# A change to a kernel

A Trainium2 kernel in raw Bass. Each change is traced through the code before it is run; then its result is given, and at the end why.

## The inputs

From the reference program:

~~~python
kernel_name = 'mk_prb_d1_jaxref_r8_5c19c8'
_drawn_inputs = setup_inputs
def setup_inputs(seed: int=0):
    np.random.seed(seed)
    _w = jnp.asarray
    def _L0_attn_setup():
        import jax, jax.numpy as jnp
        import numpy as np
        D_MODEL = 256
        N_HEADS = 16
        HEAD_DIM = D_MODEL // N_HEADS
        B, T = (2, 256)
        key = jax.random.key(seed)
        ks = jax.random.split(key, 9)
        s = 0.02
        x = jax.random.normal(ks[0], (B, T, D_MODEL), dtype=jnp.float32)
        Wq = jax.random.normal(ks[1], (N_HEADS, D_MODEL, HEAD_DIM), dtype=jnp.float32) * s
        bq = jax.random.normal(ks[2], (N_HEADS, HEAD_DIM), dtype=jnp.float32) * s
        Wk = jax.random.normal(ks[3], (N_HEADS, D_MODEL, HEAD_DIM), dtype=jnp.float32) * s
        bk = jax.random.normal(ks[4], (N_HEADS, HEAD_DIM), dtype=jnp.float32) * s
        Wv = jax.random.normal(ks[5], (N_HEADS, D_MODEL, HEAD_DIM), dtype=jnp.float32) * s
        bv = jax.random.normal(ks[6], (N_HEADS, HEAD_DIM), dtype=jnp.float32) * s
        Wo = jax.random.normal(ks[7], (D_MODEL, D_MODEL), dtype=jnp.float32) * s
        bo = jax.random.normal(ks[8], (D_MODEL,), dtype=jnp.float32) * s
        return {'x': x, 'Wq': Wq, 'bq': bq, 'Wk': Wk, 'bk': bk, 'Wv': Wv, 'bv': bv, 'Wo': Wo, 'bo': bo}
    _L0_attn_in = _L0_attn_setup()
    def _L0_ffn_setup():
        import jax, jax.numpy as jnp
        import numpy as np
        NUM_EXPERTS = 8
        TOP_K = 2
        HIDDEN = 256
        INTER = 256
        SWIGLU_LIMIT = 7.0
        BATCH, SEQ = (4, 256)
        key = jax.random.key(seed)
        k0, k1, k2, k3, k4 = jax.random.split(key, 5)
        x = jax.random.normal(k0, (BATCH, SEQ, HIDDEN), jnp.float32)
        Wr = jax.random.normal(k1, (HIDDEN, NUM_EXPERTS), jnp.float32) * 0.02
        Wg = jax.random.normal(k2, (NUM_EXPERTS, HIDDEN, INTER), jnp.float32) * 0.02
        Wu = jax.random.normal(k3, (NUM_EXPERTS, HIDDEN, INTER), jnp.float32) * 0.02
        Wd = jax.random.normal(k4, (NUM_EXPERTS, INTER, HIDDEN), jnp.float32) * 0.02
        return {'hidden_states': x, 'Wr': Wr, 'Wg': Wg, 'Wu': Wu, 'Wd': Wd}
    _L0_ffn_in = _L0_ffn_setup()
    _d = {'L0_attn_x': _L0_attn_in['x'], 'L0_attn_Wq': _L0_attn_in['Wq'], 'L0_attn_bq': _L0_attn_in['bq'], 'L0_attn_Wk': _L0_attn_in['Wk'], 'L0_attn_bk': _L0_attn_in['bk'], 'L0_attn_Wv': _L0_attn_in['Wv'], 'L0_attn_bv': _L0_attn_in['bv'], 'L0_attn_Wo': _L0_attn_in['Wo'], 'L0_attn_bo': _L0_attn_in['bo'], 'L0_ffn_Wr': _L0_ffn_in['Wr'], 'L0_ffn_Wg': _L0_ffn_in['Wg'], 'L0_ffn_Wu': _L0_ffn_in['Wu'], 'L0_ffn_Wd': _L0_ffn_in['Wd']}
    _x0 = _d['L0_attn_x']
    _d['L0_attn_x'] = jax.random.normal(jax.random.fold_in(jax.random.key(seed), 1), (2, 1024, 256), dtype=_x0.dtype)
    del _x0
    return _d
def setup_inputs(seed=0):
    import zlib
    import numpy as np
    out = dict(_drawn_inputs(seed))
    spreads = {}
    factors = {'L0_attn_Wq': 8.0,
     'L0_attn_bq': 8.0,
     'L0_attn_Wk': 8.0,
     'L0_attn_bk': 64.0,
     'L0_attn_Wv': 6.421,
     'L0_attn_bv': 8.0,
     'L0_attn_Wo': 5.035,
     'L0_attn_bo': 9.348,
     'L0_ffn_Wr': 5.46,
     'L0_ffn_Wg': 4.738,
     'L0_ffn_Wu': 4.684,
     'L0_ffn_Wd': 4.687}
    for name, (base, spread) in spreads.items():
        noise = np.random.default_rng([zlib.crc32(name.encode()), seed]).standard_normal(out[name].shape)
        drawn = base * np.exp(spread * noise) if base else spread * noise
        out[name] = jnp.asarray(drawn.astype(out[name].dtype))
    for name, factor in factors.items():
        out[name] = (out[name] * factor).astype(out[name].dtype)
    return out
~~~

## The kernel

This version passes the check below. Parts that the changes do not touch are left out, as marked.

~~~python
from contextlib import ExitStack
import concourse.bass as bass
import numpy as np
from concourse import mybir
F32 = mybir.dt.float32
BF16 = mybir.dt.bfloat16
I32 = mybir.dt.int32
U32 = mybir.dt.uint32
ALU = mybir.AluOpType
ACT = mybir.ActivationFunctionType
AX = mybir.AxisListType
P = 128
B, T, D = 2, 1024, 256
H, HD = 16, 16
E, F = 8, 256
N = B * T
NT = N // P
TB = T // P
DC = D // P
EPS = 1e-5
SCALE = HD ** -0.5
LIMIT = 7.0
NEG = -3.0e38
BANK = 512
UH = 4
G = H // UH
UNITS = B * G
PARTS = 3
RUNS = ((0, 0, 0, 3), (3 * HD, 1, 0, 2), (5 * HD, 2, 0, 1))
MAXROW = 6 * HD
KROWS = MAXROW + PARTS
SLOTS = 3
VW = HD + 1
VROW = H * VW + 32 - VW
STEPS = [(c, j) for c in range(T // BANK) for j in range((c + 1) * BANK // P)]
NS = len(STEPS)
CHUNKS = [(h, i, s) for h in range(UH) for i in range(TB) for s in range(i * P // BANK + 1)]
NCH = len(CHUNKS)
SPS = UH + 1
SCORE_RING, NAT_RING = 2, 3
LAST_UNIT = UH * NS * (UNITS - 1)
NCH_COLS = sum(min(P * (i + 1) - BANK * s, BANK) for _, i, s in CHUNKS)
STEP_COLS = 10000
TILE_GAP = 6
QKS = B * 2 * (H * HD // P) * (T // BANK)
ZS = 6
LATE = NT - 4
MAX_TILES = 2 * N // P + E - 1
PAD = 4 * N
CONSTS = 7
NAT_EARLY = 12
QK_GAP = 3
LIST_EARLY, LIST_TO = 4, 6 * SPS
EXPERTS_FROM, EXPERTS_TO = 9 * SPS + 3, 84 * SPS
SUM_FROM = EXPERTS_TO + 8
def step_span(n):
    c, j = STEPS[n]
    t0 = max(P * j, BANK * c)
    return t0, BANK * (c + 1) - t0
def diagonal(n):
    c, j = STEPS[n]
    return P * j >= BANK * c
DIAG = [sum(diagonal(m) for m in range(n)) for n in range(NS + 1)]
def qk_tile(k):
    return k // 8, k // 4 % 2, k % 2, k // 2 % 2
def stored(k, part):
    return part if qk_tile(k)[2] else PARTS - 1 - part
# ... lines 68 to 70 left out
        width = step_span(s // SPS % NS)[1]
# ... lines 72 to 81 left out
def score_bank(k):
    return k % (SCORE_RING + NAT_RING if k >= LAST_UNIT else SCORE_RING)
def make_plan():
    def qk(k):
        return [(kind, i) for i in (k, k + 1) for kind in ("qk_first", "qk")] + [("qk_lo", k), ("qk_lo", k + 1)]
# ... lines 87 to 101 left out
    def at(slot, *stages):
        beside[min(slot, last_slot - 1)].extend(stages)
# ... lines 104 to 118 left out
    for i in range(LIST_EARLY, NT):
        at((i - LIST_EARLY) * LIST_TO // (NT - LIST_EARLY), ("list", i))
    at(LIST_TO + 2, ("list_load",))
    at(LIST_TO + 6, ("token",))
    at(LIST_TO + 7, ("gather", 0), ("gather", 1))
    starts = tile_starts()
    for i, s in enumerate(starts):
        at(s, ("moe_x", i))
        if i + 2 < MAX_TILES:
            at(s, ("gather", i + 2))
        at(s + 2, ("moe_gu_first", i))
        at(s + 3, ("moe_gu", i))
        at(s + 4, ("moe_hid", i))
        at(s + 7, ("moe_h", i))
        at(s + 10, ("moe_y", i), ("scatter", i))
    taken = [s + i for s in starts for i in (2, 3)]
    for t in range(LATE):
        half_done = SPS * ((G * (t // TB) + G - 1) * NS + (6 if t % TB < 4 else NS + 2))
        s = half_done + t % 4 * (3 if t >= TB else 6)
        while s + 1 in taken:
# ... lines 139 to 146 left out
    naturals = [("nat", u, m) for u in range(1, UNITS) for m in range(NCH)]
    lead = NS - 2
    chunk_at = [(i - NAT_EARLY) * lead * SPS // (NCH - NAT_EARLY) if i < NCH else
                SPS * (lead + (i - NCH) // 4) + (i - NCH) % 4 for i in range(len(naturals))]
    chunks = [[] for _ in range(last_slot)]
    for s, stage in list(zip(chunk_at, naturals))[NAT_EARLY:]:
        chunks[s].append(stage)
    for g in range(NS * UNITS):
        u, n = divmod(g, NS)
        half = (u, 0) if n == 5 else (u - 1, 1) if n == 1 and u else None
        for q in range(SPS):
            slot = SPS * g + q
            plan += [("s", g, q)] if q < UH else [("pv", g - 1)] if g else []
            plan += chunks[slot]
            for _, unit, m in chunks[slot]:
                if m == NCH - 1:
                    plan += [("negate", unit)]
            if q == 1 and half:
                plan += [("y_t", *half), ("norm", *half)]
            plan += beside[slot]
            if q == 0 and n == NS - 2 and u + 1 < UNITS:
                plan += [("neg", u + 1)]
            if q == 0 and n == 0 and u and u + 2 < UNITS:
                plan += [("load", u + 2)]
            if g and n in (4, 0) and q == UH:
                plan += [("y_copy", (g - 1) // NS, 0 if n == 4 else 1)]
    last = UNITS - 1
    plan += [("pv", NS * UNITS - 1), ("y_copy", last, 1), ("y_t", last, 1), ("norm", last, 1)]
    plan += [("proj_t", LATE)]
    for t in range(LATE, NT):
        plan += ([("proj_t", t + 1)] if t + 1 < NT else []) + [("proj", t), ("out", t)]
    return plan
PLAN = make_plan()
# ... lines 180 to 190 left out
FILLS = [[st for st in PLAN if bank_of(st) == bank] for bank in range(2)]
FILL_AT = {st: (bank, n) for bank in range(2) for n, st in enumerate(FILLS[bank])}
def build(nc, x_d, wqk_d, wvr_d, bqk_d, bv_d, wo_d, bo_d, wgu_d, wd_d, out_d):
    with ExitStack() as ctx:
        def sb(name, shape, dt=F32):
            return ctx.enter_context(nc.sbuf_tensor(name, shape, dt))
        def sem(name):
            return ctx.enter_context(nc.semaphore(name))
        xn_d = nc.dram_tensor("xn_rows", [N, D], F32).ap()
        qk_d = nc.dram_tensor("qk_parts", [2, 2, PARTS, HD, H // 2, N], BF16).ap()
        slot_d = nc.dram_tensor("slot_values", [MAX_TILES * P, 1], I32).ap()
        z_d = nc.dram_tensor("expert_rows", [2 * N, D], F32).ap()
# ... lines 203 to 214 left out
        neghalf = sb("neghalf", [P, 4])
        stage = sb("stage", [P, 2, PARTS, T], BF16)
        resid = sb("resid", [P, 2, BANK])
        v = sb("v", [P, NT, VROW])
        packq = sb("packq", [P, SLOTS, UH, T], BF16)
        packk = sb("packk", [P, SLOTS, UH, T], BF16)
        probs = sb("probs", [P, 2, UH, BANK])
        xn = probs[:, :, :, :].rearrange("p a h n -> p (a h n)").rearrange("p (t d) -> p t d", d=D)
        maskrow = sb("maskrow", [P, BANK], BF16)
        mxa = sb("mxa", [P, 2, UH, TB])
        mxb = sb("mxb", [P, 2, UH, TB // 2])
        negm = sb("negm", [P, PARTS, UH, TB], BF16)
        negr = sb("negr", [P, UH, TB])
        negt = sb("negt", [P, P], BF16)
        yraw = sb("yraw", [P, BANK])
        rec = sb("rec", [P, 4, UH])
        y = sb("y", [P, TB, D])
# ... lines 232 to 234 left out
        lower = sb("lower", [P, P], BF16)
        ones = sb("ones", [P, P], BF16)
        iota8 = sb("iota8", [P, E])
        iota128 = sb("iota128", [P, NT])
# ... lines 239 to 252 left out
        tend = sb("tend", [P, E])
        one8 = sb("one8", [P, E])
        sbase = sb("sbase", [P, E])
        place = sb("place", [P, NT, E])
        prod = sb("prod", [P, 2, NT, E])
        posf = sb("posf", [P, 2, NT])
        posi = sb("posi", [P, 2, NT], I32)
        postile = sb("postile", [P, 2, NT], I32)
        posrow = sb("posrow", [P, 2, NT], I32)
        pos = sb("pos", [P, 2, NT], U32)
        below = sb("below", [P, MAX_TILES, E])
        eidf = sb("eidf", [P, MAX_TILES])
        eid = sb("eid", [P, MAX_TILES], I32)
        slots = sb("slots", [P, MAX_TILES], I32)
        clip = sb("clip", [P, MAX_TILES], I32)
        token = sb("token", [P, MAX_TILES], I32)
        wgu = sb("wgu", [P, E * DC * 2 * F])
        wd = xnt_moe[:, :, :].rearrange("p c n -> p (c n)")
        xg = sb("xg", [P, 2, D])
        xgt = sb("xgt", [P, 2, DC, P])
        tanh = sb("tanh", [P, 2, F])
        hid = sb("hid", [P, 2, F])
        hidt = sb("hidt", [P, 2, DC, P])
        yo = sb("yo", [P, 2, D])
        z = stage[:, :, :, :].rearrange("p a b t -> p (a b t)").bitcast(F32).rearrange("p (r k d) -> p r k d", k=2, d=D)
        ps_s = ctx.enter_context(nc.psum_tensor("ps_s", [P, SCORE_RING + NAT_RING, BANK], F32))
        ps_y = ctx.enter_context(nc.psum_tensor("ps_y", [P, BANK], F32))
        ps_w = ctx.enter_context(nc.psum_tensor("ps_w", [P, 2, BANK], F32))
        filled = [sem(f"filled{i}") for i in range(2)]
        freed = [sem(f"freed{i}") for i in range(2)]
        x_in = [sem(f"x_in{q}") for q in range(4)]
        wqk_in = sem("wqk_in")
        wvr_in = sem("wvr_in")
        wo_in = sem("wo_in")
        wgu_in = sem("wgu_in")
        wd_in = sem("wd_in")
        consts = sem("consts")
        const_step = sem("const_step")
        v_ones = sem("v_ones")
        ln_step = sem("ln_step")
        var_ready = sem("var_ready")
        rstd_ready = sem("rstd_ready")
        xn_ready = sem("xn_ready")
        xn_out = sem("xn_out")
        qk_hi = sem("qk_hi")
        qk_mid = sem("qk_mid")
        qk_lo = sem("qk_lo")
        qk_out = [sem(f"qk_out{i}") for i in range(2)]
        v_ready = sem("v_ready")
        bias_wide = sem("bias_wide")
        residual_ready = sem("residual_ready")
        pack_in = [sem(f"pack_in{i}") for i in range(SLOTS)]
        maxrow_zero = sem("maxrow_zero")
        nat_ready = sem("nat_ready")
        max_done = sem("max_done")
        neg_step = sem("neg_step")
        neg_cols = sem("neg_cols")
        neg_in = [sem(f"neg_in{i}") for i in range(SLOTS)]
        scores_ready = sem("scores_ready")
        probs_ready = sem("probs_ready")
        probs_masked = sem("probs_masked")
        pv_done = sem("pv_done")
        y_raw = sem("y_raw")
        rec_ready = sem("rec_ready")
        sum_step = sem("sum_step")
        route_step = sem("route_step")
        gate_logit = sem("gate_logit")
        gate_exp = sem("gate_exp")
        hots_ready = sem("hots_ready")
        pos_ready = sem("pos_ready")
        list_init = sem("list_init")
# ... lines 324 to 334 left out
        def wait_room(pe, stage):
            bank, n = FILL_AT[stage]
            if n:
                pe.wait_ge(freed[bank], n)
            return bank, filled[bank]
        def wait_filled(eng, stage):
            bank, n = FILL_AT[stage]
            eng.wait_ge(filled[bank], n + 1)
            return bank
        def wait_freed(eng, stage):
            bank, n = FILL_AT[stage]
            eng.wait_ge(freed[bank], n + 1)
        def walk(stages):
            for kind, *args in PLAN:
                if kind in stages:
                    stages[kind](*args)
        PACKS = 2 * len(RUNS)
        def span_rows(q):
            return slice(4 * q, 4 * q + 4)
        block = ctx.enter_context(nc.Block())
        @block.sync
        def _(sp):
            def store(w):
                b, grp, _, n = qk_tile(2 * w)
                sp.wait_ge(qk_hi, 2 * w + 2)
                sp.wait_ge(qk_mid, 2 * w + 2)
                sp.wait_ge(qk_lo, 2 * w + 2)
                for part in range(PARTS):
                    cols = slice(T * b + BANK * n, T * b + BANK * (n + 1))
                    sp.dma_start(qk_d[:, grp, part, :, :, cols].rearrange("o d h t -> (d h) o t"),
                                 stage[:, w % 2, part, :].rearrange("p (o t) -> p o t", o=2)).then_inc(qk_out[w % 2], 16)
            def load(u):
                b, g = divmod(u, G)
                grp, h0 = divmod(UH * g, H // 2)
                if u >= SLOTS:
                    sp.wait_ge(scores_ready, UH * NS * (u - SLOTS + 1))
                for s in qk_out:
                    sp.wait_ge(s, 16 * PARTS * (2 * b + g // 2 + 1))
                for row, *first, length in RUNS:
                    for op, pack in enumerate((packq, packk)):
                        src = qk_d[op, grp, first[op]:first[op] + length, :, h0:h0 + UH, T * b:T * b + T]
                        sp.dma_start(pack[row:row + HD * length, u % SLOTS, :, :],
                                     src.rearrange("r d h t -> (r d) h t")).then_inc(pack_in[u % SLOTS], 16)
            def neg_rows(u):
                wait_freed(sp, ("neg", u))
                for part in range(PARTS):
                    dst = packq[MAXROW + part:MAXROW + part + 1, u % SLOTS, :, :]
                    sp.dma_start(dst.rearrange("o h (i t) -> o (h i) t", t=P),
                                 negt[32 * part:32 * part + 32, :]).then_inc(neg_in[u % SLOTS], 16)
            def load_wgu(e):
                w = E * DC * 2 * F // 8
                sp.dma_start(wgu[:, w * e:w * (e + 1)], wgu_d[:, w * e:w * (e + 1)]).then_inc(wgu_in, 16)
            def load_wd(e):
                w = E * DC * D // 8
                if e == 0:
                    for k in range(QKS - 2, QKS):
                        wait_freed(sp, ("qk", k))
                    for t in range(NT - 2, NT):
                        wait_freed(sp, ("v", t))
                sp.dma_start(wd[:, w * e:w * (e + 1)], wd_d[:, w * e:w * (e + 1)]).then_inc(wd_in, 16)
            def load_list():
                sp.wait_ge(list_out, 16 * 2 * NT)
                sp.dma_start(slots[:, :], slot_d.rearrange("(p i) o -> p (i o)", p=P)).then_inc(list_in, 16)
            def load_z(t):
                if t == 0:
                    for s in range(2):
                        sp.wait_ge(scatter_out[s], 16 * len(range(s, MAX_TILES, 2)))
                    for s in qk_out:
                        sp.wait_ge(s, 16 * PARTS * QKS // 4)
                if t >= ZS:
                    sp.wait_ge(summed, t - ZS + 1)
                sp.dma_start(z[:, t % ZS, :, :],
                             z_d[2 * P * t:2 * P * (t + 1), :].rearrange("(p k) d -> p k d", k=2)).then_inc(z_in[t % ZS], 16)
            def store_out(t):
                if t < LATE:
                    sp.wait_ge(summed, t + 1)
                else:
                    wait_freed(sp, ("proj", t))
                sp.dma_start(out_d[P * t:P * (t + 1), :], x[:, t, :]).then_inc(out_done, 16)
            def store_xn(q):
                sp.wait_ge(xn_ready, 4 * (q + 1))
                sp.dma_start(xn_d[P * 4 * q:P * 4 * (q + 1), :].rearrange("(t p) d -> p t d", p=P),
                             xn[:, span_rows(q), :]).then_inc(xn_out, 16)
            for q in range(4):
                sp.dma_start(x[:, span_rows(q), :],
                             x_d[P * 4 * q:P * 4 * (q + 1), :].rearrange("(t p) d -> p t d", p=P)).then_inc(x_in[q], 16)
            sp.wait_ge(consts, 1)
            sp.dma_start(slot_d.rearrange("(p c) o -> p (c o)", p=P), padv[:, :]).then_inc(list_init, 16)
            walk({"ln": store_xn, "store": store, "load": load, "neg": neg_rows, "wgu": load_wgu, "wd": load_wd,
                  "list_load": load_list, "z_load": load_z, "out": store_out})
            sp.wait_ge(out_done, 16 * NT)
        @block.gpsimd
        def _(pool):
            steps = [0]
            def chain(ins):
                ins.then_inc(const_step, 1)
                steps[0] += 1
                pool.wait_ge(const_step, steps[0])
            def inverse_deviation(q):
                pool.wait_ge(var_ready, q + 1)
                pool.tensor_tensor(rstd[:, span_rows(q)], vareps[:, span_rows(q)], neghalf[:, :], ALU.pow)\
                    .then_inc(rstd_ready, 1)
            pool.memset(padv[:, :], PAD).then_inc(consts, 1)
            chain(pool.memset(neghalf[:, :], -0.5))
            chain(pool.memset(ident[:, :], 0.0))
            chain(pool.affine_select(out=ident[:, :], in_=ident[:, :], compare_op=ALU.not_equal, fill=1.0, base=0,
                                     pattern=[[-1, P]], channel_multiplier=1))
            pool.tensor_copy(identb[:, :], ident[:, :]).then_inc(consts, 1)
            inverse_deviation(0)
            chain(pool.memset(maskrow[:, :], 0.0))
            pool.affine_select(out=maskrow[:, BANK - P:], in_=maskrow[:, BANK - P:], compare_op=ALU.is_ge, fill=NEG,
                               base=0, pattern=[[-1, P]], channel_multiplier=1).then_inc(consts, 1)
            inverse_deviation(1)
            pool.wait_ge(rstd_ready, 2)
            chain(pool.memset(packq[MAXROW:KROWS, 0, :, :], 0.0))
            pool.memset(packk[MAXROW:KROWS, 0, :, :], 1.0).then_inc(consts, 1)
            pool.wait_ge(consts, 4)
            chain(pool.memset(lower[:, :], 0.0))
            pool.affine_select(out=lower[:, :], in_=lower[:, :], compare_op=ALU.is_ge, fill=1.0, base=0,
                               pattern=[[-1, P]], channel_multiplier=1).then_inc(consts, 1)
            inverse_deviation(2)
            pool.memset(one8[:, :], 1.0)
            pool.iota(iota8[:, :], pattern=[[1, E]], base=0, channel_multiplier=0, allow_small_or_imprecise_dtypes=True)
            pool.iota(iota128[:, :], pattern=[[P, NT]], base=0, channel_multiplier=0,
                      allow_small_or_imprecise_dtypes=True)
            inverse_deviation(3)
            pool.iota(iota_t[:, :], pattern=[[1, MAX_TILES]], base=0, channel_multiplier=0,
                      allow_small_or_imprecise_dtypes=True)
            pool.iota(slot_val[:, :, :], pattern=[[2 * P, NT], [1, 2]], base=0, channel_multiplier=2).then_inc(consts, 1)
            chain(pool.memset(ones[:, :], 1.0))
            chain(pool.memset(packq[MAXROW:KROWS, 1:, :, :], 0.0))
            pool.memset(packk[MAXROW:KROWS, 1:, :, :], 1.0).then_inc(consts, 1)
            def place_tokens(i):
                if i == 0:
                    pool.wait_ge(pos_ready, 1)
                    pool.wait_ge(list_init, 16)
                for k in range(2):
                    pool.indirect_dma_start(out=slot_d, out_offset=bass.IndirectOffsetOnAxis(ap=pos[:, k, i:i + 1], axis=0),
                                            in_=slot_val[:, i, k:k + 1], in_offset=None).then_inc(list_out, 16)
            def gather(i):
                if i == 0:
                    pool.wait_ge(token_ready, 1)
                    pool.wait_ge(xn_out, 16 * 4)
                if i >= 2:
                    wait_filled(pool, ("moe_x", i - 2))
                pool.indirect_dma_start(out=xg[:, i % 2, :], out_offset=None, in_=xn_d,
                                        in_offset=bass.IndirectOffsetOnAxis(ap=token[:, i:i + 1], axis=0))\
                    .then_inc(gather_in[i % 2], 16)
            def scatter(i):
                wait_freed(pool, ("moe_y", i))
                pool.indirect_dma_start(out=z_d, out_offset=bass.IndirectOffsetOnAxis(ap=slots[:, i:i + 1], axis=0),
                                        in_=yo[:, i % 2, :], in_offset=None, bounds_check=2 * N - 1, oob_is_err=False)\
                    .then_inc(scatter_out[i % 2], 16)
            def mask(g, h):
                u, n = divmod(g, NS)
                if h == UH - 1 and diagonal(n):
                    pool.wait_ge(probs_ready, UH * (g + 1))
                    cols = probs[:, g % 2, :, 0:P]
                    pool.affine_select(out=cols, in_=cols, compare_op=ALU.is_ge, fill=0.0, base=0,
                                       pattern=[[0, UH], [1, P]], channel_multiplier=-1).then_inc(probs_masked, 1)
            def zero_rows(u):
                if u >= SLOTS:
                    pool.wait_ge(scores_ready, UH * NS * (u - SLOTS + 1))
                    pool.wait_ge(probs_masked, DIAG[NS] * (u - 2))
                    pool.memset(packq[MAXROW:KROWS, u % SLOTS, :, :], 0.0).then_inc(maxrow_zero, 1)
                    pool.wait_ge(maxrow_zero, u - SLOTS + 1)
            walk({"list": place_tokens, "gather": gather, "scatter": scatter, "s": mask, "load": zero_rows})
        @block.scalar
        def _(act):
            def copy_xnt(q, c):
                bank = wait_filled(act, ("xnt", q, c))
                act.copy(xnt_moe[:, c, 4 * P * q:4 * P * (q + 1)], ps_w[:, bank, :]).then_inc(freed[bank], 1)
            def qk_hi_part(k):
                _, grp, op, n = qk_tile(k)
                w = k // 2
                if k == 0:
                    act.wait_ge(wqk_in, 32)
                bank = wait_filled(act, ("qk", k))
                if w >= 2:
                    act.wait_ge(qk_out[w % 2], 16 * PARTS * (w // 2))
                act.activation(stage[:, w % 2, stored(k, 0), BANK * op:BANK * (op + 1)], ps_w[:, bank, :], ACT.Identity,
                               bias=bqk[:, op, grp:grp + 1], scale=1.0).then_inc(qk_hi, 1)
            def qk_mid_part(k):
                wait_freed(act, ("qk", k))
                cols = slice(BANK * (k % 2), BANK * (k % 2 + 1))
                act.copy(stage[:, k // 2 % 2, stored(k, 1), cols], resid[:, k % 2, :]).then_inc(qk_mid, 1)
            def copy_v(t):
                if t == 0:
                    act.wait_ge(v_ones, 1)
                bank = wait_filled(act, ("v", t))
                dst = v[:, t, 0:H * VW].rearrange("p (h w) -> p h w", w=VW)[:, :, 0:HD]
                act.copy(dst, ps_w[:, bank, 0:H * HD].rearrange("p (h w) -> p h w", w=HD)).then_inc(v_ready, 1)
                act.copy(lg[:, t, :], ps_w[:, bank, H * HD:H * HD + E]).then_inc(freed[bank], 1)
            def gates():
                act.wait_ge(gate_logit, 1)
                act.activation(eg[:, :], dl[:, :], ACT.Exp).then_inc(gate_exp, 1)
            def exps(g, h):
                _, width = step_span(g % NS)
                k = UH * g + h
                act.wait_ge(scores_ready, k + 1)
                if g == 0 and h == 0:
                    act.wait_ge(xn_out, 16 * 4)
                if g >= 2 and h == 0:
                    act.wait_ge(pv_done, g - 1)
                act.activation(probs[:, g % 2, h, 0:width], ps_s[:, score_bank(k), 0:width], ACT.Exp, scale=SCALE)\
                   .then_inc(probs_ready, 1)
            def copy_y(u, c):
                act.wait_ge(pv_done, NS * u + (4 if c == 0 else NS))
                if 2 * u + c:
                    wait_filled(act, ("y_t", *divmod(2 * u + c - 1, 2)))
                act.copy(yraw[:, :], ps_y[:, :]).then_inc(y_raw, 1)
            def copy_yt(t):
                bank = wait_filled(act, ("proj_t", t))
                wait_filled(act, ("proj", t - 2) if t >= 2 else ("bias",))
                act.copy(yt[:, t % 2, :, :], ps_w[:, bank, 0:D].rearrange("p (a t) -> p a t", a=DC)).then_inc(freed[bank], 1)
            def copy_xgt(i):
                bank = wait_filled(act, ("moe_x", i))
                if i >= 2:
                    wait_filled(act, ("moe_gu", i - 2))
                act.copy(xgt[:, i % 2, :, :], ps_w[:, bank, 0:D].rearrange("p (c t) -> p c t", c=DC)).then_inc(freed[bank], 1)
            def silu_gate(i):
                bank = wait_filled(act, ("moe_gu", i))
                if i >= 2:
                    wait_freed(act, ("moe_gu", i - 2))
                act.activation(tanh[:, i % 2, :], ps_w[:, bank, 0:F], ACT.Tanh, scale=0.5).then_inc(tanh_ready, 1)
            def copy_hidt(i):
                bank = wait_filled(act, ("moe_h", i))
                if i >= 2:
                    wait_filled(act, ("moe_y", i - 2))
                act.copy(hidt[:, i % 2, :, :], ps_w[:, bank, 0:F].rearrange("p (c t) -> p c t", c=DC)).then_inc(freed[bank], 1)
            def copy_yo(i):
                bank = wait_filled(act, ("moe_y", i))
                if i >= 2:
                    act.wait_ge(scatter_out[i % 2], 16 * (i // 2))
                act.mul(yo[:, i % 2, :], ps_w[:, bank, 0:D], 0.5).then_inc(freed[bank], 1)
# ... lines 570 to 574 left out
            act.dma_start(bo[:, :], bo_d.partition_broadcast(P)).then_inc(wo_in, 16)
            walk({"xnt": copy_xnt, "v": copy_v, "qk": qk_hi_part, "qk_lo": qk_mid_part, "top": gates, "s": exps,
                  "y_copy": copy_y,
                  "proj_t": copy_yt, "moe_x": copy_xgt, "moe_gu": silu_gate, "moe_h": copy_hidt, "moe_y": copy_yo})
        @block.vector
        def _(dve):
            count = {}
            def chain(s, ins):
                ins.then_inc(s, 1)
                count[s.name] = count.get(s.name, 0) + 1
                dve.wait_ge(s, count[s.name])
            def variance(q):
                dve.wait_ge(x_in[q], 16)
                for t in range(4 * q, 4 * q + 4):
                    ins = dve.bn_stats(stats[:, t, :], x[:, t, :])
                chain(ln_step, ins)
                for t in range(4 * q, 4 * q + 4):
                    ins = dve.bn_aggr(mv[:, t, :], stats[:, t, :])
                chain(ln_step, ins)
                dve.tensor_scalar(vareps[:, span_rows(q)], mv[:, span_rows(q), 1], EPS, None, ALU.add).then_inc(var_ready, 1)
            def normalise_rows(q):
                dve.wait_ge(rstd_ready, q + 1)
                for t in range(4 * q, 4 * q + 4):
                    dve.tensor_scalar(xn[:, t, :], x[:, t, :], mv[:, t, 0:1], rstd[:, t:t + 1], ALU.subtract, ALU.mult)\
                       .then_inc(xn_ready, 1)
            def qk_resid_part(k):
                _, grp, op, n = qk_tile(k)
                bank, _ = FILL_AT[("qk", k)]
                dve.wait_ge(qk_hi, k + 1)
                if k >= 2:
                    dve.wait_ge(qk_lo, k - 1)
                dve.scalar_tensor_tensor(resid[:, k % 2, :], ps_w[:, bank, :], bqk[:, op, grp:grp + 1],
                                         stage[:, k // 2 % 2, stored(k, 0), BANK * op:BANK * (op + 1)], ALU.add, ALU.subtract)\
                   .then_inc(freed[bank], 1)
            def qk_lo_part(k):
                w, op = divmod(k, 2)
                cols = slice(BANK * op, BANK * (op + 1))
                dve.wait_ge(qk_mid, k + 1)
                dve.tensor_tensor(stage[:, w % 2, stored(k, 2), cols], resid[:, k % 2, :], stage[:, w % 2, stored(k, 1), cols],
                                  ALU.subtract).then_inc(qk_lo, 1)
            def widen_v_bias():
                dve.wait_ge(wvr_in, 32)
                dve.tensor_copy(yt[:, 0, :, :], bv[:, :].unsqueeze(2).to_broadcast([P, DC, P])).then_inc(bias_wide, 1)
            def add_bias():
                bank = wait_filled(dve, ("bias",))
                dve.wait_ge(wo_in, 32)
                dve.tensor_tensor(bo[:, :], ps_w[:, bank, 0:D], bo[:, :], ALU.add).then_inc(freed[bank], 1)
            def add_bias_to_x(t):
                wait_freed(dve, ("bias",))
                dve.tensor_tensor(x[:, t, :], x[:, t, :], bo[:, :], ALU.add).then_inc(residual_ready, 1)
            def row_max(u, m):
                h, i, s = CHUNKS[m]
                n = NCH * u + m
                width = min(P * (i + 1) - BANK * s, BANK)
                into = mxa[:, u % 2, h, i:i + 1] if s == 0 else mxb[:, u % 2, h, i - TB // 2:i - TB // 2 + 1]
                chunk = ps_s[:, SCORE_RING + n % NAT_RING, 0:width]
                if n == 0:
                    dve.wait_ge(consts, 3)
                dve.wait_ge(nat_ready, n + 1)
                if s == i * P // BANK:
                    ins = dve.tensor_tensor_reduce(out=chunk, in0=chunk, in1=maskrow[:, BANK - width:], scale=1.0,
                                                   scalar=NEG, op0=ALU.add, op1=ALU.max, accum_out=into)
                else:
# ... lines 638 to 649 left out
            def copy_neg(u):
                bank = wait_filled(dve, ("neg", u))
                if u:
                    dve.wait_ge(neg_in[(u - 1) % SLOTS], 16 * PARTS * ((u - 1) // SLOTS + 1))
                dve.tensor_copy(negt[0:96, :], ps_w[0:96, bank, 0:P // 2].bitcast(BF16)).then_inc(freed[bank], 1)
            def normalise(u, c):
                bank = wait_filled(dve, ("y_t", u, c))
                part = ps_w[:, bank, :].rearrange("p (t h w) -> p t h w", t=4, h=UH)
                chain(rec_ready, dve.reciprocal(rec[:, :, :], part[:, :, :, HD]))
                g = u % G
                if u == G:
                    wait_filled(dve, ("proj_t", 4 * c + 3))
                dst = y[:, 4 * c:4 * c + 4, UH * HD * g:UH * HD * (g + 1)].rearrange("p t (h w) -> p t h w", h=UH)
                dve.tensor_tensor(dst, part[:, :, :, 0:HD], rec[:, :, :].unsqueeze(3).to_broadcast([P, 4, UH, HD]),
                                  ALU.mult).then_inc(freed[bank], 1)
            def add_experts(t):
# ... lines 666 to 674 left out
            def add_projection(t):
                bank = wait_filled(dve, ("proj", t))
                if t >= LATE:
                    dve.wait_ge(summed, t + 1)
                else:
                    dve.wait_ge(residual_ready, t + 1)
                dve.tensor_tensor(x[:, t, :], ps_w[:, bank, 0:D], x[:, t, :], ALU.add).then_inc(freed[bank], 1)
            def best_two():
                for t in range(NT - 2, NT):
                    wait_freed(dve, ("v", t))
                dve.wait_ge(consts, CONSTS)
                for t in range(NT):
                    ins = dve.max(top[:, t, :], lg[:, t, :])
# ... lines 688 to 693 left out
                for k in range(2):
                    ins = dve.tensor_tensor(hot[:, k, :, :], iota8[:, :].unsqueeze(1).to_broadcast([P, NT, E]),
                                            topf[:, :, k:k + 1].to_broadcast([P, NT, E]), ALU.is_equal)
                chain(route_step, ins)
                dve.tensor_tensor(hots[:, :, :], hot[:, 0, :, :], hot[:, 1, :, :], ALU.add).then_inc(hots_ready, 1)
            def place_slots():
                wait_filled(dve, ("route",))
                chain(route_step, dve.tensor_tensor(fits[:, :, :], ps_w[:, 0, P:P + E].unsqueeze(2).to_broadcast([P, E, NT]),
                                                    iota128[:, :].unsqueeze(1).to_broadcast([P, E, NT]), ALU.is_gt))
                chain(route_step, dve.tensor_reduce(ntile[:, :], fits[:, :, :], op=ALU.add, axis=AX.X))
                chain(route_step, dve.tensor_tensor_scan(tend[:, :], one8[:, :], ntile[:, :], 0.0, ALU.mult, ALU.add))
                chain(route_step, dve.tensor_tensor(sbase[:, :], tend[:, :], ntile[:, :], ALU.subtract))
                chain(route_step, dve.scalar_tensor_tensor(
                    place[:, :, :], sbase[:, :].unsqueeze(1).to_broadcast([P, NT, E]), float(P),
                    ps_w[:, 0, 0:P].rearrange("p (t e) -> p t e", e=E), ALU.mult, ALU.add))
                for k in range(2):
# ... lines 710 to 716 left out
                dve.scalar_tensor_tensor(pos[:, :, :], posrow[:, :, :], float(MAX_TILES), postile[:, :, :],
                                         ALU.mult, ALU.add).then_inc(pos_ready, 1)
                chain(route_step, dve.tensor_tensor(below[:, :, :], iota_t[:, :].unsqueeze(2).to_broadcast([P, MAX_TILES, E]),
                                                    tend[:, :].unsqueeze(1).to_broadcast([P, MAX_TILES, E]), ALU.is_ge))
                chain(route_step, dve.tensor_reduce(eidf[:, :], below[:, :, :], op=ALU.add, axis=AX.X))
                dve.tensor_scalar(eid[:, :], eidf[:, :], float(E - 1), None, ALU.min).then_inc(eid_ready, 1)
# ... lines 723 to 726 left out
            def token_of_slot():
                dve.wait_ge(list_in, 16)
                chain(route_step, dve.tensor_scalar(clip[:, :], slots[:, :], float(2 * N - 1), None, ALU.min))
                dve.tensor_scalar(token[:, :], clip[:, :], 1, None, ALU.logical_shift_right).then_inc(token_ready, 1)
            def hidden(i):
                bank, _ = FILL_AT[("moe_gu", i)]
                dve.wait_ge(tanh_ready, i + 1)
                if i >= 2:
                    wait_filled(dve, ("moe_h", i - 2))
                chain(hid_step, dve.scalar_tensor_tensor(tanh[:, i % 2, :], tanh[:, i % 2, :], 1.0, ps_w[:, bank, 0:F],
                                                         ALU.add, ALU.mult))
                dve.scalar_tensor_tensor(hid[:, i % 2, :], tanh[:, i % 2, :], 2 * LIMIT, ps_w[:, bank, F:2 * F],
                                         ALU.min, ALU.mult).then_inc(freed[bank], 1)
            def first_constants(w):
                if w == 1:
                    dve.memset(v[:, :, 0:H * VW].rearrange("p t (h w) -> p t h w", w=VW)[:, :, :, HD:VW], 1.0)
                    dve.memset(v[:, :, H * VW:VROW], 1.0).then_inc(v_ones, 1)
                    widen_v_bias()
            walk({"stats": variance, "ln": normalise_rows, "qk": qk_resid_part, "qk_lo": qk_lo_part,
                  "store": first_constants, "top": best_two, "place": place_slots, "token": token_of_slot,
                  "bias": add_bias, "residual": add_bias_to_x, "nat": row_max, "negate": negate_max, "neg": copy_neg,
                  "norm": normalise, "moe_hid": hidden, "sum": add_experts, "proj": add_projection})
        @block.tensor
        def _(pe):
            expert = {}
            def transpose_xn(q, c):
                if q == 0 and c == 0:
                    pe.wait_ge(consts, 2)
                bank, full = wait_room(pe, ("xnt", q, c))
                pe.wait_ge(xn_ready, 4 * q + 4)
                for t in range(4):
                    ins = pe.transpose(ps_w[:, bank, P * t:P * (t + 1)], xn[:, 4 * q + t, P * c:P * (c + 1)], ident[:, :])
                ins.then_inc(full, 1)
            def qk_product(k, c):
                b, grp, op, n = qk_tile(k)
                bank, _ = FILL_AT[("qk", k)]
                cols = slice(T * b + BANK * n, T * b + BANK * (n + 1))
                return pe.matmul(ps_w[:, bank, :], wqk[:, op, c, P * grp:P * (grp + 1)], xnt_moe[:, c, cols],
                                 start=c == 0, stop=c == DC - 1)
            def project_qk_first(k):
                b, grp, op, n = qk_tile(k)
                if k == 0:
                    pe.wait_ge(wqk_in, 32)
                if grp == op == 0:
                    for c in range(DC):
                        wait_freed(pe, ("xnt", 2 * b + n, c))
                wait_room(pe, ("qk", k))
                qk_product(k, 0)
            def project_qk(k):
                qk_product(k, 1).then_inc(filled[FILL_AT[("qk", k)][0]], 1)
# ... lines 777 to 787 left out
            def route():
                pe.wait_ge(hots_ready, 1)
                bank, full = wait_room(pe, ("route",))
                pe.matmul(ps_w[:, bank, 0:P], lower[:, :], hots[:, :, :], start=True, stop=False, skip_group_check=True)
                for t in range(NT - 1):
                    left = NT - 1 - t
                    pe.matmul(ps_w[:, bank, E * (t + 1):P].rearrange("p (t e) -> p t e", e=E), ones[:, :],
                              hots[:, t:t + 1, :].to_broadcast([P, left, E]), start=False, stop=t == NT - 2,
                              skip_group_check=True)
                for t in range(NT):
                    ins = pe.matmul(ps_w[:, bank, P:P + E], ones[:, :], hots[:, t, :], start=False, stop=t == NT - 1,
                                    skip_group_check=True)
                ins.then_inc(full, 1)
            def project_bias():
                pe.wait_ge(bias_wide, 1)
                pe.wait_ge(wo_in, 32)
                bank, full = wait_room(pe, ("bias",))
                for c in range(DC):
                    ins = pe.matmul(ps_w[:, bank, 0:D], yt[:, 0, c, :], wo[:, c, :], start=c == 0, stop=c == DC - 1)
                ins.then_inc(full, 1)
            def natural(u, m):
                h, i, s = CHUNKS[m]
                n = NCH * u + m
                width = min(P * (i + 1) - BANK * s, BANK)
                if m == 0:
                    if u == 0:
                        pe.wait_ge(consts, 4)
                    elif u == 1:
                        pe.wait_ge(consts, CONSTS)
                    pe.wait_ge(pack_in[u % SLOTS], 16 * PACKS * (u // SLOTS + 1))
                    if u >= SLOTS:
                        pe.wait_ge(maxrow_zero, u - SLOTS + 1)
                if n >= NAT_RING:
                    pe.wait_ge(max_done, n - NAT_RING + 1)
                pe.matmul(ps_s[:, SCORE_RING + n % NAT_RING, 0:width], packq[0:KROWS, u % SLOTS, h, P * i:P * (i + 1)],
                          packk[0:KROWS, u % SLOTS, h, BANK * s:BANK * s + width], start=True, stop=True)\
                  .then_inc(nat_ready, 1)
            def transpose_neg(u):
                pe.wait_ge(neg_cols, u + 1)
                bank, full = wait_room(pe, ("neg", u))
                pe.transpose(ps_w[0:96, bank, 0:P // 2].bitcast(BF16), negm[:, :, :, :].rearrange("p a h i -> p (a h i)"),
                             identb[:, :]).then_inc(full, 1)
            def scores(g, h):
                u, n = divmod(g, NS)
                t0, width = step_span(n)
                j = STEPS[n][1]
                k = UH * g + h
                if n == 0 and h == 0:
                    pe.wait_ge(neg_in[u % SLOTS], 16 * PARTS * (u // SLOTS + 1))
                before = [m for m in range(k) if score_bank(m) == score_bank(k)]
                if before:
                    pe.wait_ge(probs_ready, before[-1] + 1)
                elif k >= LAST_UNIT:
                    pe.wait_ge(max_done, NCH * UNITS)
                pe.matmul(ps_s[:, score_bank(k), 0:width], packk[0:KROWS, u % SLOTS, h, P * j:P * (j + 1)],
                          packq[0:KROWS, u % SLOTS, h, t0:t0 + width], start=True, stop=True).then_inc(scores_ready, 1)
            def weigh_v(g):
                u, n = divmod(g, NS)
                c, j = STEPS[n]
                t0, width = step_span(n)
                b, gr = divmod(u, G)
                if g == 0:
                    pe.wait_ge(v_ready, NT)
                pe.wait_ge(probs_ready, UH * (g + 1))
                if diagonal(n):
                    pe.wait_ge(probs_masked, DIAG[NS] * u + DIAG[n + 1])
                if j == 0 and 2 * u + c:
                    pe.wait_ge(y_raw, 2 * u + c)
                last = (c + 1) * BANK // P - 1
                for h in range(UH):
                    at = VW * (UH * gr + h)
                    ins = pe.matmul(ps_y[32 * h:32 * h + 32, t0 - BANK * c:BANK], v[:, TB * b + j, at:at + 32],
                                    probs[:, g % 2, h, 0:width], start=j == 0, stop=j == last, skip_group_check=True)
                ins.then_inc(pv_done, 1)
            def transpose_y(u, c):
                pe.wait_ge(y_raw, 2 * u + c + 1)
                bank, full = wait_room(pe, ("y_t", u, c))
                for t in range(4):
                    ins = pe.transpose(ps_w[:, bank, P * t:P * (t + 1)], yraw[:, P * t:P * (t + 1)], ident[:, :])
                ins.then_inc(full, 1)
            def transpose_heads(t):
                if t % 4 == 0:
                    wait_freed(pe, ("y_t", G * (t // TB) + G - 1, t // 4 % 2))
                bank, full = wait_room(pe, ("proj_t", t))
                for c in range(DC):
                    ins = pe.transpose(ps_w[:, bank, P * c:P * (c + 1)], y[:, t % TB, P * c:P * (c + 1)], ident[:, :])
                ins.then_inc(full, 1)
            def project(t):
                if t == 0:
                    pe.wait_ge(wo_in, 32)
                wait_freed(pe, ("proj_t", t))
                bank, full = wait_room(pe, ("proj", t))
                for c in range(DC):
                    ins = pe.matmul(ps_w[:, bank, 0:D], yt[:, t % 2, c, :], wo[:, c, :], start=c == 0, stop=c == DC - 1)
                ins.then_inc(full, 1)
            def transpose_rows(i):
                pe.wait_ge(gather_in[i % 2], 16 * (i // 2 + 1))
                bank, full = wait_room(pe, ("moe_x", i))
                for c in range(DC):
                    ins = pe.transpose(ps_w[:, bank, P * c:P * (c + 1)], xg[:, i % 2, P * c:P * (c + 1)], ident[:, :])
                ins.then_inc(full, 1)
            def gu_product(i, c):
                bank, _ = FILL_AT[("moe_gu", i)]
                return pe.matmul(ps_w[:, bank, :], xgt[:, i % 2, c, :],
                                 wgu[:, bass.ds(expert[i] * (DC * 2 * F) + c * 2 * F, 2 * F)],
                                 start=c == 0, stop=c == DC - 1)
            def gate_up_first(i):
                if i == 0:
                    pe.wait_ge(eid_ready, 1)
                    pe.wait_ge(wgu_in, 16 * 8)
                    pe.wait_ge(wd_in, 16 * 8)
                expert[i] = pe.value_load(eid[0:1, i:i + 1], min_val=0, max_val=E - 1)
                wait_freed(pe, ("moe_x", i))
                wait_room(pe, ("moe_gu", i))
                gu_product(i, 0)
            def gate_up(i):
                gu_product(i, 1).then_inc(filled[FILL_AT[("moe_gu", i)][0]], 1)
            def transpose_hidden(i):
                wait_freed(pe, ("moe_gu", i))
                bank, full = wait_room(pe, ("moe_h", i))
                for c in range(DC):
                    ins = pe.transpose(ps_w[:, bank, P * c:P * (c + 1)], hid[:, i % 2, P * c:P * (c + 1)], ident[:, :])
                ins.then_inc(full, 1)
            def down(i):
                wait_freed(pe, ("moe_h", i))
                bank, full = wait_room(pe, ("moe_y", i))
                for c in range(DC):
                    ins = pe.matmul(ps_w[:, bank, 0:D], hidt[:, i % 2, c, :],
                                    wd[:, bass.ds(expert[i] * (DC * D) + c * D, D)], start=c == 0, stop=c == DC - 1)
                ins.then_inc(full, 1)
            walk({"xnt": transpose_xn, "qk_first": project_qk_first, "qk": project_qk, "v": project_v, "route": route,
                  "bias": project_bias, "nat": natural,
                  "neg": transpose_neg, "s": scores, "pv": weigh_v, "y_t": transpose_y, "proj_t": transpose_heads,
# ... lines 921 to 923 left out
_SHAPES = {
    "x": (N, D), "wqk": (P, 2, DC, H * HD), "wvr": (P, DC, H * HD + E), "bqk": (P, 2, 2), "bv": (P, DC),
    "wo": (P, DC, D), "bo": (D,), "wgu": (P, E * DC * 2 * F), "wd": (P, E * DC * D),
}
def kernel(**inputs):
# ... lines 929 to 931 left out
    def chunked(w):
        return w.reshape(-1, P, w.shape[-1]).transpose(1, 0, 2)
    def heads(w):
        return w.transpose(1, 0, 2).reshape(D, H * HD)
    def groups(w):
        return np.moveaxis(w.reshape(2, H // 2, -1, HD), (2, 0, 3, 1), (0, 1, 2, 3)).reshape(-1, H * HD)
    def experts(w):
        return np.stack([chunked(m) for m in w], axis=1).reshape(P, -1)
    arrays = {
# ... lines 941 to 946 left out
        "bo": a["L0_attn_bo"],
        "wgu": experts(np.concatenate([a["L0_ffn_Wg"], a["L0_ffn_Wu"]], axis=2)),
        "wd": experts(a["L0_ffn_Wd"]),
    }
    arrays = {f"in_{k}": np.ascontiguousarray(val) for k, val in arrays.items()}
    nc = bacc.Bacc("TRN2", target_bir_lowering=False, num_devices=1)
    args = {k: nc.dram_tensor(f"in_{k}", _SHAPES[k], F32, kind="ExternalInput").ap() for k in _SHAPES}
    out = nc.dram_tensor("out", (N, D), F32, kind="ExternalOutput").ap()
    build(nc, args["x"], args["wqk"], args["wvr"], args["bqk"], args["bv"], args["wo"], args["bo"], args["wgu"],
          args["wd"], out)
    r = run_bass_kernel_spmd(nc, [arrays], core_ids=[0])
    return r.results[0]["out"].reshape(B, T, D)
~~~

## The check

Each version is built for the chip and then run in the instruction-level simulator with its race detector on. The run must end, and the outputs must be finite and agree with the reference within bounds. A version can fail by a data race, a semaphore race, a deadlock, NaN or inf, wrong values, a read of memory that it has not written, or a refusal by the build. The simulator fills memory that was never written with NaN and refuses most reads of bytes that still belong to an earlier tile.

## Change 1, to the kernel above

~~~diff
--- before.py
+++ after.py
@@ -268,6 +268,7 @@
         token = sb("token", [P, MAX_TILES], I32)
         wgu = sb("wgu", [P, E * DC * 2 * F])
         wd = xnt_moe[:, :, :].rearrange("p c n -> p (c n)")
+        ones_row = wgu[:, 0:T // 2].bitcast(BF16)
         xg = sb("xg", [P, 2, D])
         xgt = sb("xgt", [P, 2, DC, P])
         tanh = sb("tanh", [P, 2, F])
@@ -302,7 +303,7 @@
         bias_wide = sem("bias_wide")
         residual_ready = sem("residual_ready")
         pack_in = [sem(f"pack_in{i}") for i in range(SLOTS)]
-        maxrow_zero = sem("maxrow_zero")
+        ones_in = sem("ones_in")
         nat_ready = sem("nat_ready")
         max_done = sem("max_done")
         neg_step = sem("neg_step")
@@ -383,6 +384,8 @@
                                  negt[32 * part:32 * part + 32, :]).then_inc(neg_in[u % SLOTS], 16)
             def load_wgu(e):
                 w = E * DC * 2 * F // 8
+                if e == 0:
+                    sp.wait_ge(ones_in, 16)
                 sp.dma_start(wgu[:, w * e:w * (e + 1)], wgu_d[:, w * e:w * (e + 1)]).then_inc(wgu_in, 16)
             def load_wd(e):
                 w = E * DC * D // 8
@@ -420,6 +423,9 @@
                              x_d[P * 4 * q:P * 4 * (q + 1), :].rearrange("(t p) d -> p t d", p=P)).then_inc(x_in[q], 16)
             sp.wait_ge(consts, 1)
             sp.dma_start(slot_d.rearrange("(p c) o -> p (c o)", p=P), padv[:, :]).then_inc(list_init, 16)
+            sp.wait_ge(consts, 4)
+            sp.dma_start(packk[MAXROW:KROWS, :, :, :].rearrange("p s h t -> p (s h) t"),
+                         ones_row[MAXROW:KROWS, :].unsqueeze(1).to_broadcast([PARTS, SLOTS * UH, T])).then_inc(ones_in, 16)
             walk({"ln": store_xn, "store": store, "load": load, "neg": neg_rows, "wgu": load_wgu, "wd": load_wd,
                   "list_load": load_list, "z_load": load_z, "out": store_out})
             sp.wait_ge(out_done, 16 * NT)
@@ -445,9 +451,7 @@
             pool.affine_select(out=maskrow[:, BANK - P:], in_=maskrow[:, BANK - P:], compare_op=ALU.is_ge, fill=NEG,
                                base=0, pattern=[[-1, P]], channel_multiplier=1).then_inc(consts, 1)
             inverse_deviation(1)
-            pool.wait_ge(rstd_ready, 2)
-            chain(pool.memset(packq[MAXROW:KROWS, 0, :, :], 0.0))
-            pool.memset(packk[MAXROW:KROWS, 0, :, :], 1.0).then_inc(consts, 1)
+            pool.memset(ones_row[MAXROW:KROWS, :], 1.0).then_inc(consts, 1)
             pool.wait_ge(consts, 4)
             chain(pool.memset(lower[:, :], 0.0))
             pool.affine_select(out=lower[:, :], in_=lower[:, :], compare_op=ALU.is_ge, fill=1.0, base=0,
@@ -461,9 +465,7 @@
             pool.iota(iota_t[:, :], pattern=[[1, MAX_TILES]], base=0, channel_multiplier=0,
                       allow_small_or_imprecise_dtypes=True)
             pool.iota(slot_val[:, :, :], pattern=[[2 * P, NT], [1, 2]], base=0, channel_multiplier=2).then_inc(consts, 1)
-            chain(pool.memset(ones[:, :], 1.0))
-            chain(pool.memset(packq[MAXROW:KROWS, 1:, :, :], 0.0))
-            pool.memset(packk[MAXROW:KROWS, 1:, :, :], 1.0).then_inc(consts, 1)
+            pool.memset(ones[:, :], 1.0).then_inc(consts, 1)
             def place_tokens(i):
                 if i == 0:
                     pool.wait_ge(pos_ready, 1)
@@ -492,13 +494,7 @@
                     cols = probs[:, g % 2, :, 0:P]
                     pool.affine_select(out=cols, in_=cols, compare_op=ALU.is_ge, fill=0.0, base=0,
                                        pattern=[[0, UH], [1, P]], channel_multiplier=-1).then_inc(probs_masked, 1)
-            def zero_rows(u):
-                if u >= SLOTS:
-                    pool.wait_ge(scores_ready, UH * NS * (u - SLOTS + 1))
-                    pool.wait_ge(probs_masked, DIAG[NS] * (u - 2))
-                    pool.memset(packq[MAXROW:KROWS, u % SLOTS, :, :], 0.0).then_inc(maxrow_zero, 1)
-                    pool.wait_ge(maxrow_zero, u - SLOTS + 1)
-            walk({"list": place_tokens, "gather": gather, "scatter": scatter, "s": mask, "load": zero_rows})
+            walk({"list": place_tokens, "gather": gather, "scatter": scatter, "s": mask})
         @block.scalar
         def _(act):
             def copy_xnt(q, c):
@@ -810,17 +806,11 @@
                 n = NCH * u + m
                 width = min(P * (i + 1) - BANK * s, BANK)
                 if m == 0:
-                    if u == 0:
-                        pe.wait_ge(consts, 4)
-                    elif u == 1:
-                        pe.wait_ge(consts, CONSTS)
                     pe.wait_ge(pack_in[u % SLOTS], 16 * PACKS * (u // SLOTS + 1))
-                    if u >= SLOTS:
-                        pe.wait_ge(maxrow_zero, u - SLOTS + 1)
                 if n >= NAT_RING:
                     pe.wait_ge(max_done, n - NAT_RING + 1)
-                pe.matmul(ps_s[:, SCORE_RING + n % NAT_RING, 0:width], packq[0:KROWS, u % SLOTS, h, P * i:P * (i + 1)],
-                          packk[0:KROWS, u % SLOTS, h, BANK * s:BANK * s + width], start=True, stop=True)\
+                pe.matmul(ps_s[:, SCORE_RING + n % NAT_RING, 0:width], packq[0:MAXROW, u % SLOTS, h, P * i:P * (i + 1)],
+                          packk[0:MAXROW, u % SLOTS, h, BANK * s:BANK * s + width], start=True, stop=True)\
                   .then_inc(nat_ready, 1)
             def transpose_neg(u):
                 pe.wait_ge(neg_cols, u + 1)
@@ -832,6 +822,8 @@
                 t0, width = step_span(n)
                 j = STEPS[n][1]
                 k = UH * g + h
+                if g == 0 and h == 0:
+                    pe.wait_ge(ones_in, 16)
                 if n == 0 and h == 0:
                     pe.wait_ge(neg_in[u % SLOTS], 16 * PARTS * (u // SLOTS + 1))
                 before = [m for m in range(k) if score_bank(m) == score_bank(k)]
~~~

### Trace

1. The hunks, in order.
- New view `ones_row = wgu[:, 0:T // 2].bitcast(BF16)`: the first 512 fp32 of each `wgu` partition, seen as 1024 bf16.
- Semaphore `maxrow_zero` is replaced by `ones_in`.
- `load_wgu(0)` on SP gains `sp.wait_ge(ones_in, 16)`.
- SP prologue gains `sp.wait_ge(consts, 4)` and a DMA from `ones_row[96:99]` into `packk[96:99]`, all slots, incrementing `ones_in`.
- Pool: `wait_ge(rstd_ready, 2)` and the slot-0 memsets go; `memset(ones_row[96:99], 1.0)` gives the fourth `consts` increment.
- Pool: the memsets of slots 1 and 2 go; `memset(ones)` gives the seventh increment.
- Pool: `zero_rows` goes, with its four semaphore lines.
- PE `natural`: waits on `consts` and `maxrow_zero` go; the contraction covers rows 0:96 instead of 0:99.
- PE `scores`: waits `ones_in >= 16` at g = 0, h = 0.

2. Counting `consts`: padv 1, identb 2, maskrow 3, ones_row 4, lower 5, slot_val 6, ones 7. That equals `CONSTS = 7`. All increments come from Pool. `best_two` still waits for 7, now tied directly to `ones`, and PE `route` reads `ones` behind `hots_ready`, which `best_two` increments after that wait.

3. Does SP's new wait for 4 close a cycle? Before the fourth increment Pool runs `inverse_deviation(0)` and `(1)`, which wait `var_ready >= 1, 2`. `variance(q)` needs only `x_in[q]`, and SP issues the four x loads before the new wait. DVE `normalise_rows` needs only `rstd_ready` from Pool. The order of "stats" and "ln" in the plan is left out (lines 87 to 101). In the passing code Pool passes the same two waits before increment 4, and SP's first walk stages, `store_xn` and `store`, feed only `xn_out` and `qk_out`. The printed DVE stages wait on those only indirectly, as in the qk stages, which need finished `xnt` tiles. No cycle shows in the printed lines.

4. Can the wait for 4 be met by a different increment? Values 1 to 3 come earlier on the same engine, and the fifth increment sits behind `pool.wait_ge(consts, 4)`, which is kept. Value 4 means the `ones_row` memset has completed.

5. The removed `pool.wait_ge(rstd_ready, 2)`. Its neighbours are now `inverse_deviation(1)`, which reads `vareps` and `neghalf` and writes `rstd`, and the memset of `wgu` partitions 96 to 98. The bytes are disjoint. The two Pool instructions can overlap across Q7 cores, but no data passes between them. `rstd` columns 4 to 7 are read by DVE behind `rstd_ready >= 2`, which stays. `inverse_deviation(2)` writes columns 8 to 11, apart from `inverse_deviation(1)`'s.

6. The new DMA. The destination `packk[96:99]` as "p (s h) t" is [3, 12, 1024] bf16; s steps 4096 elements and h steps 1024, so the merge is exact. The source [3, 1024] is broadcast to [3, 12, 1024] with a zero step in dim 1, and the dtypes are equal, so no cast is needed on SP. The Trainium skill, DMA: Bandwidth & Descriptors, allows a repeating source, forbids a repeating destination, and takes the partition from dim 0 only. Both patterns obey: dim 0 is the partition, and each destination element is named once. The same page says only the full 16 means landed; with 3 engines the sequencer posts 13 at once, but both waits on `ones_in` ask for 16 and only one DMA increments it.

7. The alias with `wgu`. `load_wgu(0)` has w = 8·2·2·256/8 = 1024 and writes columns 0:1024, covering `ones_row` (0:512). Its wait for `ones_in >= 16` orders it after the DMA's read, and through `consts >= 4` after the memset. Pieces e = 1 to 7 start at column 1024 and do not overlap. PE reads `wgu` after `wgu_in >= 128`, so no ones survive in the weights.

8. `packk` rows 96:99. The loads in `RUNS` write rows 0:48, 48:80 and 80:96, so they do not touch the ones rows. `natural` no longer reads them. `scores` reads `packk[0:99]`; the first one waits `ones_in`, and later ones are issued behind that wait on PE. The rows are written once and never again.

9. `packq` rows 96:99 are no longer zeroed. Does anything read them unwritten? `natural` stops at row 96. `scores` for unit u waits `neg_in[u % 3] >= 48·(u // 3 + 1)` at n = 0: 48 for u = 0, 1, 2; 96 for u = 3, 4, 5; 144 for u = 6, 7. `neg_rows` writes each of the three rows whole: 32 runs of 128 = 4096 = UH·T elements. Every byte read has been written. Values: the old extra rows added 0·1, so dropping them leaves the sums equal. K = 96 from partition 0 is a legal operand.

10. `zero_rows` removed; what ordered the rewrite of `packq[96:99]` for u ≥ 3? `neg_rows(u)` overwrites rows that `scores` of unit u−3 read. Chain: SP `load(u)` waits `scores_ready >= 48·(u−2)` (NS = 4 + 8 = 12), so 48 for u = 3 and 240 for u = 7. That count covers all scores of unit u−3. `load(u)` is planned at unit u−2, n = 0, and `neg(u)` at unit u−1, n = 10, so SP issues `neg_rows(u)` after that wait. Write after write against `neg_rows(u−3)`: those scores waited for its full `neg_in` count, so the same wait covers it.

11. Other waits removed with it. `probs_masked >= 8·(u−2)` made Pool's earlier masks complete before the memset. Do masks conflict among themselves without it? `mask(g)` writes `probs[:, g % 2, :, 0:128]` after `probs_ready >= 4(g+1)`. For the same slot, `exps(g)` waits `pv_done >= g−1`, and `weigh_v(g−2)` waited `probs_masked` when it was diagonal. So mask g−2 completes before mask g. Mask g−1 writes the other slot. The Pool `scores_ready` wait preceded later gather and scatter stages, which keep their own waits: `filled`, `freed`.

12. PE's removed `consts` waits. Did they cover other constants? `identb` is covered by `consts >= 2` in `transpose_xn(0, 0)`. `lower` and `ones` reach `route` via `hots_ready`. `maskrow` has DVE's own wait for 3. `slot_val` is read by Pool's DMA after `pos_ready`, which follows `best_two` on DVE by way of `route`. Each constant keeps an ordering line.

13. No certain fault was found, and no possible race survives the trace. The riskiest new access is the broadcast DMA's read of `wgu` bytes that `load_wgu(0)` later overwrites, closed by `sp.wait_ge(ones_in, 16)`. The residual risk lies in the builder's handling of the zero-step SBUF source, on which no verdict is built. The version is expected to pass.

Verdict before the run: it passes the check (chance of passing: 85 in 100).

### Result

The version failed with a data race.

~~~text
RaceCondition: Serialization hazard (Pool instruction with Q7 core 6 writing SBUF partitions 96-111 then Pool instruction with Q7 core 0 writing SBUF partitions 96-111): the earlier instruction is Pool instruction #14 and engine Pool is only synchronized with Pool instructions through #12 when the current instruction issues; two Q7 cores both reading, or both writing, the same 16 SBUF partitions at the same time can corrupt data and hang the Pool engine (seen on trn2 hardware). Make the Pool engine wait for the earlier instruction's completion before it issues the current one.
Earlier instruction:
I-323 :  PL TensorTensor wait:S[var_ready]>=2 out=[dt.float32@rstd_set+4:[[16, 128], [1, 4]]] in=[dt.float32@vareps_set+4:[[16, 128], [1, 4]], dt.float32@neghalf_set:[[4, 128], [1, 4]]] op=AluOpType.pow  update:S[rstd_ready]++1
Current instruction:
I-324 :  PL Memset out=[dt.bfloat16@wgu_set+1572864:[[16384, 3], [1, 1024]]] mode=Const constant=16256  update:S[consts]++1
~~~

## Trying a fix

The earlier instruction is the `ALU.pow` of `inverse_deviation(1)`, Pool #14. It starts at partition 0, so Q7 core 96/16 = 6 writes `rstd` on partitions 96-111. The current one is `pool.memset(ones_row[MAXROW:KROWS, :], 1.0)`; its operand starts at 96, and cores are counted from there, so core 0 writes partitions 96-98. Pool is synchronized only through #12. Step 5 saw the overlap but judged it by bytes; the hazard is by partition group. The deletion of `pool.wait_ge(rstd_ready, 2)` exposed it. A repair can make Pool wait for #14, whose increment is the second of `rstd_ready`, immediately before the memset. Later Pool work already stands behind `pool.wait_ge(consts, 4)`, and the other memsets starting at 96 are gone, so no second place needs mending.

~~~diff
--- before.py
+++ after.py
@@ -452,4 +452,5 @@
                                base=0, pattern=[[-1, P]], channel_multiplier=1).then_inc(consts, 1)
             inverse_deviation(1)
+            pool.wait_ge(rstd_ready, 2)
             pool.memset(ones_row[MAXROW:KROWS, :], 1.0).then_inc(consts, 1)
             pool.wait_ge(consts, 4)
~~~

The second `rstd_ready` increment comes from the reported pow, so its completion precedes the memset. The passing kernel had this wait before a memset with the same start partition. It needs only `var_ready >= 2`, already required by that pow, so it adds no cycle; `consts` still reaches 7. The remaining risk is a fault hidden behind this early stop, chiefly in the zero-step DMA or the removed `zero_rows`. The traced waits cover both, so passing is likely. Chance of passing: 88 in 100.

The patched version passed the check.

The run confirms that `pool.wait_ge(rstd_ready, 2)` cures the fault and that no further fault shows in the check; the patched version was not run on a chip. It orders the memset after the pow and keeps the rest of the change. Writing `ones_row[:, :]` from partition 0 would be another place to mend, since each core then keeps its own partitions; no run tested that.

## Why change 1 failed

Two Q7 cores must not both write, or both read, the same 16 partitions at once, even at disjoint bytes. That rule comes from the message. The Trainium skill, GPSIMD Engine Reference, adds that consecutive Pool instructions are no barrier between cores.

In the passing kernel the same wait preceded `pool.memset(packq[MAXROW:KROWS, 0, :, :], 0.0)`. The hazard is reported from trn2 hardware, with corrupt data or a hung Pool engine, so a chip is at risk.

The trace in hindsight. Step 5 visited the exact pair and closed it wrongly: "The bytes are disjoint. The two Pool instructions can overlap across Q7 cores, but no data passes between them." It assumed that overlap on Pool matters only through shared bytes. It never asked what the removed wait protected in the passing code.

The printed code held the clue. The memset that followed `pool.wait_ge(rstd_ready, 2)` wrote `packq` and shared no bytes with `rstd` either, so the wait served no data dependency. The later memsets of rows `MAXROW:KROWS` were guarded in the same way, by `chain(pool.memset(ones[:, :], 1.0))` and by the `probs_masked` wait in `zero_rows`. The new memset still starts at partition 96, so the guard was still needed.

Step 13's "no possible race survives the trace" is therefore false, and its residual risk was put in the wrong place: the patched version keeps the zero-step SBUF source and passed. The counts in steps 2, 7, 9 and 10 recount correctly.

To carry over. When a change adds or moves a Pool compute instruction, or removes a wait between two of them, compare it with every earlier Pool compute instruction whose completion Pool has not yet waited for. Count the Q7 cores of each operand from its start partition, here 0 and 96. If two different cores would both write, or both read, the same 16 partitions, disjoint bytes do not make the pair safe, and Pool must wait for the earlier instruction's completion before it issues the later one.
